# A change to a kernel

A Trainium2 kernel in Tile for eight cores. Each change is traced through the code before it is run; then its result is given, and at the end why.

## The inputs

From the reference program:

~~~python
kernel_name = 'mk_sandwich_d1_jaxref_r4_41892a'
~~~

The reference program's inputs, by name, type and shape, before any split over the cores:

~~~text
L0_attn_x: bfloat16 [8, 1024, 256]
L0_attn_Wq: bfloat16 [16, 256, 64]
L0_attn_Wk: bfloat16 [16, 256, 64]
L0_attn_Wv: bfloat16 [16, 256, 64]
L0_attn_Wp: bfloat16 [1024, 256]
L0_attn_bp: bfloat16 [256]
L0_attn_rel_table: bfloat16 [33, 16]
L0_ffn_W_r: bfloat16 [256, 256]
L0_ffn_W_k: bfloat16 [256, 256]
L0_ffn_W_v: bfloat16 [256, 256]
L0_ffn_mu_r: bfloat16 [256]
L0_ffn_mu_k: bfloat16 [256]
~~~

## The kernel

This version passes the check below.

~~~python
import concourse.bass as bass
from concourse import mybir
from concourse.libnrt import (
    PhysicalAddress,
    get_fabric,
    logical_to_physical_core_id,
)
from concourse.kernels.custom_comms.mesh import tile_mesh_allgather_device
from concourse.masks import make_identity
BF = mybir.dt.bfloat16
F32 = mybir.dt.float32
ALU = mybir.AluOpType
ACTF = mybir.ActivationFunctionType
ET = mybir.EngineType
PSUM = bass.MemoryType.PSUM
DRAM = bass.MemoryType.DRAM
T, C, H, D, NB = 1024, 256, 16, 64, 33
NCH = 4
LW = 272
MW = 144
EPS = 1e-5
R_LO, R_HI = 1e-30, 1e25
N_ARMS = 256
def input_shard_spec():
    return {"L0_attn_x": (("core_a", "core_b", "hbm"), None, None)}
def _peer(arm, rank):
    log = arm.logical - arm.logical % 8 + rank
    return PhysicalAddress.from_phys(
        logical_to_physical_core_id(log, arm.node_id_4), node_id=arm.node_id_4
    )
def kernel(tc, ins, outs):
    nc = tc.nc
    x_d = ins["L0_attn_x"]
    out_d = outs[0]
    from contextlib import ExitStack
    with ExitStack() as es:
        const = es.enter_context(tc.tile_pool(name="const", bufs=1))
        work = es.enter_context(tc.tile_pool(name="work", bufs=2))
        small = es.enter_context(tc.tile_pool(name="small", bufs=4))
        dram = es.enter_context(tc.tile_pool(name="dram", bufs=1, space=DRAM))
        psM = es.enter_context(tc.tile_pool(name="psM", bufs=3, space=PSUM))
        es2 = es.enter_context(ExitStack())
        ppool = es2.enter_context(tc.tile_pool(name="ppool", bufs=12))
        psS = es2.enter_context(tc.tile_pool(name="psS", bufs=5, space=PSUM))
        x_sb = const.tile([128, 8, C], BF, name="x_sb")
        wq_n = const.tile([128, H, 2, D], BF, name="wq_n")
        wk0_n = const.tile([128, H, 2, D], BF, name="wk0_n")
        wq = const.tile([128, 2, H * D], BF, name="wq")
        wk = const.tile([128, 2, H * D], BF, name="wk")
        wv = const.tile([128, H, 2, D], BF, name="wv")
        wp = const.tile([128, 8, C], BF, name="wp")
        wr_n = const.tile([128, 2, C], BF, name="wr_n")
        wk_n = const.tile([128, 2, C], BF, name="wk_n")
        wv_n = const.tile([128, 2, C], BF, name="wv_n")
        mu = const.tile([128, 2, 2], BF, name="mu")
        bprow = const.tile([128, C], BF, name="bprow")
        onescol = const.tile([128, 1], BF, name="onescol")
        onesrow = const.tile([128, 128], BF, name="onesrow")
        ident = const.tile([128, 128], BF, name="ident")
        xT = const.tile([128, 2, T], BF, name="xT")
        qk = const.tile([128, 8, 2, T], BF, name="qk")
        va = const.tile([128, 8, H, D + 1], BF, name="va")
        tabT = const.tile([H, NB], BF, name="tabT")
        negt0 = const.tile([H, 1], F32, name="negt0")
        lrow = const.tile([H, LW], BF, name="lrow")
        mask = const.tile([128, H, MW], BF, name="mask")
        ldram = dram.tile([H, LW], BF, name="ldram")
        mhalf = const.tile([128, 2], F32, name="mhalf")
        xT2 = const.tile([128, 2, T + 1], BF, name="xT2")
        wrT = const.tile([128, 2, 2, C], BF, name="wrT")
        wkT = const.tile([128, 2, 2, C], BF, name="wkT")
        wvT = const.tile([128, 2, C], BF, name="wvT")
        rinv = const.tile([128, 8, H], F32, name="rinv")
        y_out = const.tile([128, 8, C], BF, name="y_out")
        fcol = const.tile([1, 16], F32, name="fcol")
        flags = const.tile([1, 8, 16], F32, name="flags")
        fl_i = const.tile([1, 1], mybir.dt.int32, name="fl_i")
        recv = [
            const.tile([128, 8, 2, C], BF, name=f"recv{i}") for i in range(NCH)
        ]
        xv = x_d[:, :, :].rearrange("b (n p) c -> p (b n) c", p=128)
        def wview(nm, h0, h1):
            return ins[nm][h0:h1, :, :].rearrange("h (p i) d -> p h (i d)", i=2)
        nc.sync.dma_start(out=x_sb[:, 0:2, :], in_=xv[:, 0:2, :])
        for h0 in (0, 8):
            for eng, dst, nm in (
                (nc.scalar, wq_n, "L0_attn_Wq"),
                (nc.sync, wk0_n, "L0_attn_Wk"),
            ):
                eng.dma_start(
                    out=dst[:, h0 : h0 + 8].rearrange("p h i d -> p h (i d)"),
                    in_=wview(nm, h0, h0 + 8),
                )
        nc.sync.dma_start(
            out=tabT[:],
            in_=ins["L0_attn_rel_table"][:, :].rearrange("b h -> h b"),
            allow_slow_non_contiguous=True,
        )
        nc.sync.dma_start(
            out=wv[:].rearrange("p h i d -> p h (i d)"), in_=wview("L0_attn_Wv", 0, H)
        )
        for i in range(1, NCH):
            nc.sync.dma_start(out=x_sb[:, 2 * i : 2 * i + 2, :], in_=xv[:, 2 * i : 2 * i + 2, :])
        for t, nm in ((wr_n, "L0_ffn_W_r"), (wk_n, "L0_ffn_W_k"), (wv_n, "L0_ffn_W_v")):
            nc.sync.dma_start(out=t[:], in_=ins[nm][:, :].rearrange("(k p) c -> p k c", p=128))
        for j, nm in enumerate(("L0_ffn_mu_r", "L0_ffn_mu_k")):
            nc.sync.dma_start(
                out=mu[:, j, :],
                in_=ins[nm][:].rearrange("(i p) -> p i", p=128),
                allow_slow_non_contiguous=True,
            )
        nc.sync.dma_start(
            out=wp[:], in_=ins["L0_attn_Wp"][:, :].rearrange("(k p) c -> p k c", p=128)
        )
        make_identity(nc, ident[:])
        nc.gpsimd.memset(mhalf[:], -0.5)
        for h0 in (0, 8):
            for src, dst in ((wq_n, wq), (wk0_n, wk)):
                for c in range(2):
                    eng = nc.scalar.copy if c else nc.vector.tensor_copy
                    eng(
                        out=dst[:, c, D * h0 : D * h0 + 512].rearrange(
                            "p (h d) -> p h d", d=D
                        ),
                        in_=src[:, h0 : h0 + 8, c, :],
                    )
        nc.gpsimd.memset(bprow[:], 0.0)
        nc.gpsimd.memset(onescol[:], 1.0)
        nc.gpsimd.memset(fcol[:], 0.0)
        nc.gpsimd.memset(onesrow[:], 0.0)
        nc.gpsimd.memset(onesrow[0:1, :], 1.0)
        nc.sync.dma_start(out=bprow[0:1, :], in_=ins["L0_attn_bp"][:].unsqueeze(0))
        nc.gpsimd.memset(va[:, :, :, D : D + 1], 1.0)
        nc.gpsimd.memset(xT2[:, :, 0:1], 0.0)
        nc.gpsimd.memset(lrow[:, 0:127], 0.0)
        nc.gpsimd.memset(lrow[:, 127:LW], 1.0)
        nc.vector.tensor_scalar(
            out=negt0[:], in0=tabT[:, 0:1], scalar1=-1.0, scalar2=None, op0=ALU.mult
        )
        nc.scalar.activation(
            out=lrow[:, 127:143],
            in_=tabT[:, 16:0:-1],
            func=ACTF.Exp,
            bias=negt0[:],
            scale=1.0,
        )
        nc.sync.dma_start(out=ldram[:], in_=lrow[:])
        tgood = const.tile([H, 1], F32, name="tgood")
        tg = const.tile([H, 2, 16], F32, name="tg")
        nc.vector.tensor_scalar(
            out=tg[:, 0, :], in0=lrow[:, 127:143], scalar1=1e-5, scalar2=None, op0=ALU.is_ge
        )
        nc.vector.tensor_scalar(
            out=tg[:, 1, :], in0=lrow[:, 127:143], scalar1=1e5, scalar2=None, op0=ALU.is_le
        )
        nc.vector.tensor_reduce(
            out=tgood[:], in_=tg[:], op=ALU.min, axis=mybir.AxisListType.XY
        )
        lap = ldram[:]
        toep = bass.AP(lap.tensor, lap.offset, [[1, 128], [LW, H], [1, MW]])
        mrev = const.tile([128, H, MW], BF, name="mrev")
        nc.sync.dma_start(out=mrev[:], in_=toep)
        flip = const.tile([128, 128], BF, name="flip")
        nc.gpsimd.memset(flip[:], 0.0)
        nc.gpsimd.affine_select(
            out=flip[:],
            in_=flip[:],
            compare_op=ALU.not_equal,
            fill=1.0,
            base=-127,
            pattern=[[1, 128]],
            channel_multiplier=1,
        )
        mflat = mask[:].rearrange("p h w -> p (h w)")
        rflat = mrev[:].rearrange("p h w -> p (h w)")
        def maskunit(o):
            n = min(512, H * MW - o)
            ps = psM.tile([128, 512], F32, tag="m", name="mps")
            nc.tensor.matmul(
                ps[:, 0:n], lhsT=flip[:], rhs=rflat[:, o : o + n], start=True, stop=True
            )
            nc.scalar.copy(out=mflat[:, o : o + n], in_=ps[:, 0:n])
        def rstd_of(mv, n, tag):
            v = small.tile([128, n], F32, tag=f"ve{tag}", name="ve")
            nc.gpsimd.tensor_scalar(
                out=v[:], in0=mv[:, :, 1], scalar1=EPS, scalar2=None, op0=ALU.add
            )
            r = small.tile([128, n], F32, tag=f"rs{tag}", name="rs")
            nc.gpsimd.tensor_tensor(out=r[:], in0=v[:], in1=mhalf[:, 0:n], op=ALU.pow)
            return r
        def stats(src, n, tag):
            mv = small.tile([128, n, 2], F32, tag=f"mv{tag}", name="mv")
            for j in range(n):
                st = small.tile([128, 6], F32, tag=f"st{tag}", name="st")
                nc.vector.bn_stats(out=st[:], in_=src[:, j, :])
                nc.vector.bn_aggr(out=mv[:, j, :], in_=st[:])
            return mv
        def ln1(i):
            mv = stats(x_sb[:, 2 * i : 2 * i + 2, :], 2, "a")
            r = rstd_of(mv, 2, "a")
            xh = work.tile([128, 2, C], BF, tag="xh", name="xh")
            for j in range(2):
                nc.vector.tensor_scalar(
                    out=xh[:, j, :],
                    in0=x_sb[:, 2 * i + j, :],
                    scalar1=mv[:, j, 0:1],
                    scalar2=r[:, j : j + 1],
                    op0=ALU.subtract,
                    op1=ALU.mult,
                )
            pt = psM.tile([128, 2, 2, 128], BF, tag="m", name="pt")
            for c in range(2):
                for j in range(2):
                    nc.tensor.transpose(pt[:, c, j, :], xh[:, j, c::2], ident[:])
            nc.vector.tensor_copy(
                xT[:, :, 256 * i : 256 * i + 256],
                pt[:].rearrange("p c j t -> p c (j t)"),
            )
        def qkproj(p, i):
            ps = psM.tile([128, 2, 256], F32, tag="m", name="qkps")
            for w, wt in enumerate((wq, wk)):
                for c in range(2):
                    nc.tensor.matmul(
                        ps[:, w, :],
                        lhsT=wt[:, c, 128 * p : 128 * p + 128],
                        rhs=xT[:, c, 256 * i : 256 * i + 256],
                        start=(c == 0),
                        stop=(c == 1),
                    )
            nc.vector.tensor_copy(qk[:, p, :, 256 * i : 256 * i + 256], ps[:])
        def vproj(n, half):
            ps = psM.tile([128, 8, D], F32, tag="m", name="vps")
            for c in range(2):
                nc.tensor.matmul(
                    ps[:],
                    lhsT=xT[:, c, 128 * n : 128 * n + 128],
                    rhs=wv[:, 8 * half : 8 * half + 8, c, :],
                    start=(c == 0),
                    stop=(c == 1),
                )
            nc.vector.tensor_copy(va[:, n, 8 * half : 8 * half + 8, 0:D], ps[:])
        P = {}
        def scores(p, i, t):
            diag = t == i
            w = 384 if diag else 512
            ps = [psS.tile([128, 512], F32, tag="s", name="sps") for _ in range(2)]
            q0 = 256 * i
            for b in range(2):
                s = 2 * t + b
                qs = q0 + (128 if diag and b == 1 else 0)
                n = q0 + 256 - qs
                o = 256 * b
                for h in range(2):
                    nc.tensor.matmul(
                        ps[h][:, o : o + n],
                        lhsT=qk[64 * h : 64 * h + 64, p, 1, 128 * s : 128 * s + 128],
                        rhs=qk[64 * h : 64 * h + 64, p, 0, qs : qs + n],
                        start=True,
                        stop=True,
                    )
            pt = ppool.tile([128, 2, 512], BF, tag="P", name="P")
            for h in range(2):
                nc.scalar.activation(
                    out=pt[:, h, 0:w], in_=ps[h][:, 0:w], func=ACTF.Exp, scale=0.125
                )
            if diag:
                nc.gpsimd.tensor_tensor(
                    out=pt[:, :, 0:MW],
                    in0=pt[:, :, 0:MW],
                    in1=mask[:, 2 * p : 2 * p + 2, :],
                    op=ALU.mult,
                )
                nc.gpsimd.tensor_tensor(
                    out=pt[:, :, 256:384],
                    in0=pt[:, :, 256:384],
                    in1=mask[:, 2 * p : 2 * p + 2, 0:128],
                    op=ALU.mult,
                )
            elif t == i - 1:
                nc.gpsimd.tensor_tensor(
                    out=pt[96:128, :, 256:272],
                    in0=pt[96:128, :, 256:272],
                    in1=mask[96:128, 2 * p : 2 * p + 2, 128:144],
                    op=ALU.mult,
                )
            P[p, i, t] = pt
        OSB = {}
        def pv(p, i):
            if p == 0:
                OSB[i] = work.tile([128, 2, H, D], BF, tag="osb", name="o_sb")
            o_sb = OSB[i]
            acc = psM.tile([128, 2, 2, D + 1], F32, tag="m", name="acc")
            for j in range(2):
                qn = 2 * i + j
                for h in range(2):
                    for s in range(qn + 1):
                        pt = P[p, i, s // 2]
                        if s // 2 == i:
                            o = 128 * j if s % 2 == 0 else 256
                        else:
                            o = 256 * (s % 2) + 128 * j
                        nc.tensor.matmul(
                            acc[:, j, h, :],
                            lhsT=pt[:, h, o : o + 128],
                            rhs=va[:, s, 2 * p + h, :],
                            start=(s == 0),
                            stop=(s == qn),
                        )
            ri = rinv[:, 2 * i : 2 * i + 2, 2 * p : 2 * p + 2]
            nc.vector.reciprocal(out=ri, in_=acc[:, :, :, D])
            nc.vector.tensor_tensor(
                out=o_sb[:, :, 2 * p : 2 * p + 2, :],
                in0=acc[:, :, :, 0:D],
                in1=ri.unsqueeze(3).to_broadcast([128, 2, 2, D]),
                op=ALU.mult,
            )
        OT = {}
        def otrans(n):
            pt = psM.tile([128, 8, 128], BF, tag="m", name="otps")
            for k in range(8):
                nc.tensor.transpose(
                    pt[:, k, :],
                    OSB[n // 2][:, n % 2, 2 * k : 2 * k + 2, :].rearrange("p h d -> p (h d)"),
                    ident[:],
                )
            ot = work.tile([128, 8, 128], BF, tag="ot", name="ot")
            nc.vector.tensor_copy(ot[:], pt[:])
            OT[n] = ot
        X1 = {}
        XH2 = {}
        KA, TH = {}, {}
        def ypart(i):
            yp = psM.tile([128, 2, C], F32, tag="m", name="yp")
            for j in range(2):
                nc.tensor.matmul(
                    yp[:, j, :], lhsT=onesrow[:], rhs=bprow[:], start=True, stop=False
                )
                for k in range(8):
                    nc.tensor.matmul(
                        yp[:, j, :],
                        lhsT=OT[2 * i + j][:, k, :],
                        rhs=wp[:, k, :],
                        start=False,
                        stop=(k == 7),
                    )
            mv = stats(yp, 2, "b")
            r = rstd_of(mv, 2, "b")
            x1 = work.tile([128, 2, C], F32, tag="x1", name="x1")
            for j in range(2):
                nc.vector.tensor_scalar(
                    out=x1[:, j, :],
                    in0=yp[:, j, :],
                    scalar1=mv[:, j, 0:1],
                    scalar2=r[:, j : j + 1],
                    op0=ALU.subtract,
                    op1=ALU.mult,
                )
            nc.vector.tensor_tensor(
                out=x1[:], in0=x1[:], in1=x_sb[:, 2 * i : 2 * i + 2, :], op=ALU.add
            )
            X1[i] = x1
            mv2 = stats(x1, 2, "c")
            r2 = rstd_of(mv2, 2, "c")
            xh = work.tile([128, 2, C], BF, tag="xh2", name="xh2")
            for j in range(2):
                nc.vector.tensor_scalar(
                    out=xh[:, j, :],
                    in0=x1[:, j, :],
                    scalar1=mv2[:, j, 0:1],
                    scalar2=r2[:, j : j + 1],
                    op0=ALU.subtract,
                    op1=ALU.mult,
                )
            XH2[i] = xh
        def x2trans(i):
            xh = XH2[i]
            pt = psM.tile([128, 2, 2, 128], BF, tag="m", name="pt2")
            for c in range(2):
                for j in range(2):
                    nc.tensor.transpose(
                        pt[:, c, j, :], xh[:, j, 128 * c : 128 * c + 128], ident[:]
                    )
            nc.vector.tensor_copy(
                xT2[:, :, 1 + 256 * i : 257 + 256 * i],
                pt[:].rearrange("p c j t -> p c (j t)"),
            )
        def ffnprep(which):
            for nw, (src, dst) in ((which, ((wr_n, wrT), (wk_n, wkT), (wv_n, wvT))[which]),):
                pt = psM.tile([128, 2, 2, 128], BF, tag="m", name="wtps")
                for c in range(2):
                    for k in range(2):
                        nc.tensor.transpose(
                            pt[:, c, k, :], src[:, k, 128 * c : 128 * c + 128], ident[:]
                        )
                v = pt[:].rearrange("p c k t -> p c (k t)")
                if nw == 2:
                    nc.vector.tensor_copy(dst[:], v)
                else:
                    for c in range(2):
                        nc.vector.tensor_scalar(
                            out=dst[:, 0, c, :],
                            in0=v[:, c, :],
                            scalar1=mu[:, nw, c : c + 1],
                            scalar2=None,
                            op0=ALU.mult,
                        )
                        nc.vector.tensor_tensor(
                            out=dst[:, 1, c, :],
                            in0=v[:, c, :],
                            in1=dst[:, 0, c, :],
                            op=ALU.subtract,
                        )
        def ffn_k(i):
            kp = psM.tile([128, 2, 256], F32, tag="m", name="kp")
            for dt_ in range(2):
                n = 0
                for sh in range(2):
                    for c in range(2):
                        nc.tensor.matmul(
                            kp[:, dt_, :],
                            lhsT=wkT[:, sh, c, 128 * dt_ : 128 * dt_ + 128],
                            rhs=xT2[:, c, 256 * i + 1 - sh : 256 * i + 257 - sh],
                            start=(n == 0),
                            stop=(n == 3),
                        )
                        n += 1
            ka = work.tile([128, 2, 256], BF, tag="ka", name="ka")
            nc.vector.tensor_scalar(
                out=ka[:], in0=kp[:], scalar1=0.0, scalar2=None, op0=ALU.max
            )
            ka2 = work.tile([128, 2, 256], BF, tag="ka2", name="ka2")
            nc.vector.tensor_tensor(out=ka2[:], in0=ka[:], in1=kp[:], op=ALU.mult)
            KA[i] = ka2
        def ffn_r(i):
            rp = psM.tile([128, 2, C], F32, tag="m", name="rp")
            for j in range(2):
                n = 0
                t0 = 256 * i + 128 * j
                for sh in range(2):
                    for c in range(2):
                        nc.tensor.matmul(
                            rp[:, j, :],
                            lhsT=xT2[:, c, t0 + 1 - sh : t0 + 129 - sh],
                            rhs=wrT[:, sh, c, :],
                            start=(n == 0),
                            stop=(n == 3),
                        )
                        n += 1
            th = work.tile([128, 2, C], F32, tag="th", name="th")
            nc.scalar.activation(out=th[:], in_=rp[:], func=ACTF.Tanh, scale=0.5)
            TH[i] = th
        def ffn_v(i):
            ka2, th = KA[i], TH[i]
            vp = psM.tile([128, 2, C], F32, tag="m", name="vp")
            for j in range(2):
                for c in range(2):
                    nc.tensor.matmul(
                        vp[:, j, :],
                        lhsT=ka2[:, c, 128 * j : 128 * j + 128],
                        rhs=wvT[:, c, :],
                        start=(c == 0),
                        stop=(c == 1),
                    )
            z = work.tile([128, 2, C], F32, tag="z", name="z")
            nc.vector.scalar_tensor_tensor(
                out=z[:], in0=th[:], scalar=1.0, in1=vp[:], op0=ALU.add, op1=ALU.mult
            )
            mv = stats(z, 2, "d")
            v4 = small.tile([128, 2], F32, tag="v4", name="v4")
            nc.gpsimd.tensor_scalar(
                out=v4[:], in0=mv[:, :, 1], scalar1=4 * EPS, scalar2=None, op0=ALU.add
            )
            r = small.tile([128, 2], F32, tag="r4", name="r4")
            nc.gpsimd.tensor_tensor(out=r[:], in0=v4[:], in1=mhalf[:], op=ALU.pow)
            for j in range(2):
                nc.vector.tensor_scalar(
                    out=z[:, j, :],
                    in0=z[:, j, :],
                    scalar1=mv[:, j, 0:1],
                    scalar2=r[:, j : j + 1],
                    op0=ALU.subtract,
                    op1=ALU.mult,
                )
            nc.vector.tensor_tensor(
                out=y_out[:, 2 * i : 2 * i + 2, :], in0=z[:], in1=X1[i][:], op=ALU.add
            )
        ov = out_d[:, :, :].rearrange("r (n p) c -> p r n c", p=128)
        def gather(cc, i):
            for arm in tc.SwitchCoreId([ET.Pool, ET.SP], n=N_ARMS):
                rank = arm.logical % 8
                tgt = _peer(arm, 0)
                if rank:
                    mask_e = get_fabric().get_dma_mask(
                        arm.pa.rid, int(arm.pa.se_id), tgt.rid, int(tgt.se_id)
                    )
                    cc.remote_dma(
                        recv[i][:, rank, :, :],
                        y_out[:, 2 * i : 2 * i + 2, :],
                        remote_sem=cc.sems[i],
                        pid=tgt.pnc,
                        routing_id=tgt.rid,
                        dma_engine_mask=mask_e,
                    )
                else:
                    cc.wait_entry_barrier(synchronizes=[recv[i][:]])
                    tot = 0
                    for rr in range(1, 8):
                        pa = _peer(arm, rr)
                        tot += (
                            get_fabric()
                            .get_dma_mask(pa.rid, int(pa.se_id), tgt.rid, int(tgt.se_id))
                            .bit_count()
                        )
                    nc.sync.dma_start(
                        out=ov[:, 0, 2 * i : 2 * i + 2, :],
                        in_=y_out[:, 2 * i : 2 * i + 2, :],
                    )
                    cc.wait_inc(cc.sems[i], tot, acquire=[recv[i][:]])
                    for j in range(2):
                        nc.sync.dma_start(
                            out=ov[:, 1:8, 2 * i + j, :], in_=recv[i][:, 1:8, j, :]
                        )
        def schedule():
            carry = []
            for i in range(NCH):
                tiles = [(p, t) for p in range(8) for t in range(i + 1)]
                bursts = [tiles[k : k + 2] for k in range(0, len(tiles), 2)]
                nb = len(bursts)
                slots = [[] for _ in range(nb + 2)]
                for k, f in enumerate(carry):
                    slots[k // 2].append(f)
                for p in range(8):
                    b = (p * (i + 1) + i) // 2 + 2
                    slots[min(b, nb + 1)].append(lambda p=p, i=i: pv(p, i))
                fill = []
                if i == 0:
                    fill += [lambda: vproj(0, 0), lambda: vproj(0, 1)]
                    fill += [lambda: vproj(1, 0), lambda: vproj(1, 1)]
                if i + 1 < NCH:
                    fill += [lambda p=p, i=i: qkproj(p, i + 1) for p in range(8)]
                    fill += [
                        lambda n=n, h=h: vproj(n, h)
                        for n in (2 * i + 2, 2 * i + 3)
                        for h in range(2)
                    ]
                for k, f in enumerate(fill):
                    slots[k * nb // len(fill)].append(f)
                if i == 0:
                    for k in range(3):
                        slots[k].append(lambda k=k: ffnprep(k))
                if i:
                    j = i - 1
                    seq = [
                        (0, lambda j=j: otrans(2 * j)),
                        (0, lambda j=j: otrans(2 * j + 1)),
                        (1, lambda j=j: ypart(j)),
                        (4, lambda j=j: x2trans(j)),
                        (5, lambda j=j: ffn_k(j)),
                        (5, lambda j=j: ffn_r(j)),
                        (6, lambda j=j: ffn_v(j)),
                        (7, lambda j=j: ("gather", j)),
                    ]
                    for k, f in seq:
                        slots[2 + k if i > 1 else min(2 + k, 7)].append(f)
                for k in range(nb):
                    for p, t in bursts[k]:
                        yield lambda p=p, t=t, i=i: scores(p, i, t)
                    yield from slots[k]
                carry = slots[nb] + slots[nb + 1]
            yield from carry
            j = NCH - 1
            yield lambda: otrans(2 * j)
            yield lambda: otrans(2 * j + 1)
            yield lambda: ypart(j)
            yield lambda: ("flag", 0)
            yield lambda: x2trans(j)
            yield lambda: ffn_k(j)
            yield lambda: ffn_r(j)
            yield lambda: ffn_v(j)
            yield lambda: ("gather", j)
        def flag_send(cc):
            g1 = small.tile([128, 8 * H], F32, tag="g1", name="g1")
            rv = rinv[:].rearrange("p n h -> p (n h)")
            nc.gpsimd.tensor_scalar(
                out=g1[:], in0=rv, scalar1=R_LO, scalar2=None, op0=ALU.is_ge
            )
            g2 = small.tile([128, 8 * H], F32, tag="g2", name="g2")
            nc.gpsimd.tensor_scalar(
                out=g2[:], in0=rv, scalar1=R_HI, scalar2=None, op0=ALU.is_le
            )
            g3 = small.tile([128, 8 * H], F32, tag="g3", name="g3")
            nc.gpsimd.tensor_tensor(out=g3[:], in0=g1[:], in1=g2[:], op=ALU.mult)
            gm = small.tile([128, 2], F32, tag="gm", name="gm")
            nc.vector.tensor_reduce(
                out=gm[:, 0:1], in_=g3[:], op=ALU.min, axis=mybir.AxisListType.X
            )
            nc.vector.memset(gm[:, 1:2], 0.0)
            nc.vector.tensor_tensor(out=gm[0:H, 1:2], in0=tgood[:], in1=tgood[:], op=ALU.mult)
            gb = small.tile([128, 2], BF, tag="gb", name="gb")
            nc.vector.tensor_copy(gb[:], gm[:])
            fp = psM.tile([1, 2], F32, tag="m", name="fp")
            nc.tensor.matmul(fp[:], lhsT=onescol[:], rhs=gb[:], start=True, stop=True)
            nc.vector.tensor_copy(fcol[:, 0:2], fp[:])
            cc.remote_dma_broadcast_einops(
                flags[:], fcol[:], remote_sem=cc.sems[NCH], repeat="R p f -> S p R f"
            )
        def flag_recv(cc):
            cc.wait_inc(cc.sems[NCH], 16, acquire=[flags[:]])
            f1 = small.tile([1, 1], F32, tag="f1", name="f1")
            nc.vector.tensor_reduce(
                out=f1[:], in_=flags[:, :, 0:2], op=ALU.add, axis=mybir.AxisListType.XY
            )
            nc.vector.tensor_scalar(
                out=fl_i[:], in0=f1[:], scalar1=8.0 * (128 + H), scalar2=None, op0=ALU.is_lt
            )
        def exact_path():
            with ExitStack() as e3:
                sw = e3.enter_context(tc.tile_pool(name="sw", bufs=1))
                sq = e3.enter_context(tc.tile_pool(name="sq", bufs=1, space=PSUM))
                d2 = e3.enter_context(tc.tile_pool(name="d2", bufs=1, space=DRAM))
                grow = sw.tile([H, 384], F32, name="grow")
                gd = d2.tile([H, 384], F32, name="gd")
                nc.gpsimd.memset(grow[:, 0:127], -1e30)
                nc.gpsimd.memset(grow[:, 127:384], 0.0)
                nc.vector.tensor_scalar(
                    out=grow[:, 127:143],
                    in0=tabT[:, 16:0:-1],
                    scalar1=negt0[:],
                    scalar2=None,
                    op0=ALU.add,
                )
                nc.sync.dma_start(out=gd[:], in_=grow[:])
                ga = gd[:]
                for n in range(8):
                    nk = 128 * (n + 1)
                    osb = OSB[n // 2] if n % 2 else work.tile(
                        [128, 2, H, D], BF, tag="osb", name="o_sb"
                    )
                    OSB[n // 2] = osb
                    for h in range(H):
                        p, b0 = h // 2, 64 * (h % 2)
                        tp = sw.tile([128, 256], F32, tag="tp", name="tp")
                        nc.sync.dma_start(
                            out=tp[:],
                            in_=bass.AP(ga.tensor, ga.offset + 384 * h, [[1, 128], [1, 256]]),
                        )
                        ps = sq.tile([128, T], F32, tag="xs", name="xs")
                        for k0 in range(0, nk, 512):
                            k1 = min(nk, k0 + 512)
                            nc.tensor.matmul(
                                ps[:, k0:k1],
                                lhsT=qk[b0 : b0 + 64, p, 0, 128 * n : 128 * n + 128],
                                rhs=qk[b0 : b0 + 64, p, 1, k0:k1],
                                start=True,
                                stop=True,
                            )
                        sb = sw.tile([128, T], F32, tag="sb", name="sb")
                        nc.scalar.mul(sb[:, 0:nk], ps[:, 0:nk], 0.125)
                        for b in range(min(2, n + 1)):
                            k0 = nk - 128 * (b + 1)
                            nc.vector.tensor_tensor(
                                out=sb[:, k0 : k0 + 128],
                                in0=sb[:, k0 : k0 + 128],
                                in1=tp[:, 128 * b : 128 * b + 128][:, ::-1],
                                op=ALU.add,
                            )
                        mx = small.tile([128, 1], F32, tag="xmx", name="xmx")
                        nc.vector.tensor_reduce(
                            out=mx[:], in_=sb[:, 0:nk], op=ALU.max, axis=mybir.AxisListType.X
                        )
                        nc.vector.tensor_scalar(
                            out=mx[:], in0=mx[:], scalar1=-1.0, scalar2=None, op0=ALU.mult
                        )
                        pe = sw.tile([128, T], BF, tag="pe", name="pe")
                        rs = small.tile([128, 1], F32, tag="xrs", name="xrs")
                        nc.scalar.activation(
                            out=pe[:, 0:nk], in_=sb[:, 0:nk], func=ACTF.Exp, bias=mx[:], scale=1.0
                        )
                        nc.vector.tensor_reduce(
                            out=rs[:], in_=pe[:, 0:nk], op=ALU.add, axis=mybir.AxisListType.X
                        )
                        nc.vector.reciprocal(out=rs[:], in_=rs[:])
                        tq = sq.tile([128, 8, 128], BF, tag="xt", name="xt")
                        for s in range(n + 1):
                            nc.tensor.transpose(
                                tq[:, s, :], pe[:, 128 * s : 128 * s + 128], ident[:]
                            )
                        pT = sw.tile([128, 8, 128], BF, tag="pT", name="pT")
                        nc.vector.tensor_copy(pT[:, 0 : n + 1, :], tq[:, 0 : n + 1, :])
                        acc = sq.tile([128, D], F32, tag="xa", name="xa")
                        for s in range(n + 1):
                            nc.tensor.matmul(
                                acc[:],
                                lhsT=pT[:, s, :],
                                rhs=va[:, s, h, 0:D],
                                start=(s == 0),
                                stop=(s == n),
                            )
                        nc.vector.tensor_scalar(
                            out=osb[:, n % 2, h, :],
                            in0=acc[:],
                            scalar1=rs[:],
                            scalar2=None,
                            op0=ALU.mult,
                        )
                    otrans(n)
                    if n % 2:
                        i = n // 2
                        ypart(i)
                        x2trans(i)
                        ffn_k(i)
                        ffn_r(i)
                        ffn_v(i)
                        tile_mesh_allgather_device(
                            tc,
                            recv[i][:].rearrange("p r n c -> p r (n c)"),
                            y_out[:, 2 * i : 2 * i + 2, :].rearrange("p n c -> p (n c)"),
                            "R p f -> S p R f",
                            replica_groups=[list(range(8))],
                        )
                        for j in range(2):
                            nc.sync.dma_start(
                                out=ov[:, :, 2 * i + j, :], in_=recv[i][:, :, j, :]
                            )
        with tc.collective(
            replica_groups=[list(range(8))],
            shared_outs=[t[:] for t in recv] + [flags[:]],
            sems=NCH + 1,
        ) as cc:
            with tc.manual_schedule(engines={ET.PE, ET.Activation}):
                for i in range(2):
                    ln1(i)
                for p in range(8):
                    qkproj(p, 0)
                for o in range(0, H * MW, 512):
                    maskunit(o)
                for i in range(2, NCH):
                    ln1(i)
                for f in schedule():
                    g = f()
                    if g is not None and g[0] == "flag":
                        flag_send(cc)
                    elif g is not None:
                        if g[1] == NCH - 1:
                            flag_recv(cc)
                        gather(cc, g[1])
        es2.close()
        bad = nc.values_load(
            fl_i[:], skip_runtime_bounds_check_because="only compared with zero"
        )
        with tc.If(bad != 0):
            exact_path()
~~~

## The check

Each version is built for the chip and then run in the instruction-level simulator with its race detector on. The run must end, and the outputs must be finite and agree with the reference within bounds. A version can fail by a data race, a semaphore race, a deadlock, NaN or inf, wrong values, a read of memory that it has not written, or a refusal by the build. The simulator fills memory that was never written with NaN and refuses most reads of bytes that still belong to an earlier tile. Tile gives a tile its slot at its first write; tiles of one tag take their slots in the order in which the code first writes them, while other ready work may be reordered; a deadlock over slots is found when the kernel is built. The race detector takes semaphore waits and drains, with what follows from them, as order. Queue order serves between TensorE's matmuls and transposes, except in the row-tile case below; on another engine it does not order a compute instruction's write after an earlier compute instruction's read, whatever the distance. It also counts as data races, when nothing orders them, two engines on one PSUM bank and 32-partition quadrant, reads included; two matmuls from different row tiles of one tiling mode into one bank and quadrant; and two Pool instructions in which different Q7 cores both read or both write the same 16 partitions, the cores being counted from each operand's start partition. A wait on an engine's compute instruction covers its earlier compute instructions. Most reads of SBUF or PSUM bytes last written under another tensor's name are refused, padding included.

## Change 1, to the kernel above

~~~diff
--- before.py
+++ after.py
@@ -81,26 +81,30 @@
         xv = x_d[:, :, :].rearrange("b (n p) c -> p (b n) c", p=128)
         def wview(nm, h0, h1):
             return ins[nm][h0:h1, :, :].rearrange("h (p i) d -> p h (i d)", i=2)
-        nc.sync.dma_start(out=x_sb[:, 0:2, :], in_=xv[:, 0:2, :])
-        for h0 in (0, 8):
-            for eng, dst, nm in (
-                (nc.scalar, wq_n, "L0_attn_Wq"),
-                (nc.sync, wk0_n, "L0_attn_Wk"),
-            ):
-                eng.dma_start(
-                    out=dst[:, h0 : h0 + 8].rearrange("p h i d -> p h (i d)"),
-                    in_=wview(nm, h0, h0 + 8),
-                )
+        def load_w(eng, dst, nm, h0, n):
+            eng.dma_start(
+                out=dst[:, h0 : h0 + n].rearrange("p h i d -> p h (i d)"),
+                in_=wview(nm, h0, h0 + n),
+            )
+        def load_x(i):
+            nc.sync.dma_start(out=x_sb[:, 2 * i : 2 * i + 2, :], in_=xv[:, 2 * i : 2 * i + 2, :])
+        load_x(0)
+        load_w(nc.scalar, wq_n, "L0_attn_Wq", 0, 4)
+        load_w(nc.sync, wk0_n, "L0_attn_Wk", 0, 4)
         nc.sync.dma_start(
             out=tabT[:],
             in_=ins["L0_attn_rel_table"][:, :].rearrange("b h -> h b"),
             allow_slow_non_contiguous=True,
         )
-        nc.sync.dma_start(
-            out=wv[:].rearrange("p h i d -> p h (i d)"), in_=wview("L0_attn_Wv", 0, H)
-        )
-        for i in range(1, NCH):
-            nc.sync.dma_start(out=x_sb[:, 2 * i : 2 * i + 2, :], in_=xv[:, 2 * i : 2 * i + 2, :])
+        load_w(nc.scalar, wq_n, "L0_attn_Wq", 4, 4)
+        load_w(nc.sync, wk0_n, "L0_attn_Wk", 4, 4)
+        load_w(nc.sync, wv, "L0_attn_Wv", 0, 8)
+        load_x(1)
+        load_w(nc.sync, wq_n, "L0_attn_Wq", 8, 8)
+        load_w(nc.sync, wk0_n, "L0_attn_Wk", 8, 8)
+        load_w(nc.sync, wv, "L0_attn_Wv", 8, 8)
+        load_x(2)
+        load_x(3)
         for t, nm in ((wr_n, "L0_ffn_W_r"), (wk_n, "L0_ffn_W_k"), (wv_n, "L0_ffn_W_v")):
             nc.sync.dma_start(out=t[:], in_=ins[nm][:, :].rearrange("(k p) c -> p k c", p=128))
         for j, nm in enumerate(("L0_ffn_mu_r", "L0_ffn_mu_k")):
@@ -112,54 +116,56 @@
         nc.sync.dma_start(
             out=wp[:], in_=ins["L0_attn_Wp"][:, :].rearrange("(k p) c -> p k c", p=128)
         )
+        warm = const.tile([128, 256], BF, name="warm")
+        nc.vector.memset(warm[:], 0.0)
+        nc.gpsimd.memset(mhalf[:], -0.5)
         make_identity(nc, ident[:])
-        nc.gpsimd.memset(mhalf[:], -0.5)
-        for h0 in (0, 8):
+        nc.gpsimd.memset(onesrow[:], 0.0)
+        nc.gpsimd.memset(onesrow[0:1, :], 1.0)
+        nc.gpsimd.memset(bprow[:], 0.0)
+        nc.sync.dma_start(out=bprow[0:1, :], in_=ins["L0_attn_bp"][:].unsqueeze(0))
+        nc.gpsimd.memset(onescol[:], 1.0)
+        nc.gpsimd.memset(fcol[:], 0.0)
+        nc.gpsimd.memset(va[:, :, :, D : D + 1], 1.0)
+        nc.gpsimd.memset(xT2[:, :, 0:1], 0.0)
+        def relay(h0, n):
             for src, dst in ((wq_n, wq), (wk0_n, wk)):
                 for c in range(2):
-                    eng = nc.scalar.copy if c else nc.vector.tensor_copy
-                    eng(
-                        out=dst[:, c, D * h0 : D * h0 + 512].rearrange(
+                    (nc.scalar.copy if c else nc.vector.tensor_copy)(
+                        out=dst[:, c, D * h0 : D * (h0 + n)].rearrange(
                             "p (h d) -> p h d", d=D
                         ),
-                        in_=src[:, h0 : h0 + 8, c, :],
-                    )
-        nc.gpsimd.memset(bprow[:], 0.0)
-        nc.gpsimd.memset(onescol[:], 1.0)
-        nc.gpsimd.memset(fcol[:], 0.0)
-        nc.gpsimd.memset(onesrow[:], 0.0)
-        nc.gpsimd.memset(onesrow[0:1, :], 1.0)
-        nc.sync.dma_start(out=bprow[0:1, :], in_=ins["L0_attn_bp"][:].unsqueeze(0))
-        nc.gpsimd.memset(va[:, :, :, D : D + 1], 1.0)
-        nc.gpsimd.memset(xT2[:, :, 0:1], 0.0)
+                        in_=src[:, h0 : h0 + n, c, :],
+                    )
+        mrev = const.tile([128, H, MW], BF, name="mrev")
+        tgood = const.tile([H, 1], F32, name="tgood")
+        tg = const.tile([H, 2, 16], F32, name="tg")
         nc.gpsimd.memset(lrow[:, 0:127], 0.0)
         nc.gpsimd.memset(lrow[:, 127:LW], 1.0)
-        nc.vector.tensor_scalar(
-            out=negt0[:], in0=tabT[:, 0:1], scalar1=-1.0, scalar2=None, op0=ALU.mult
-        )
-        nc.scalar.activation(
-            out=lrow[:, 127:143],
-            in_=tabT[:, 16:0:-1],
-            func=ACTF.Exp,
-            bias=negt0[:],
-            scale=1.0,
-        )
-        nc.sync.dma_start(out=ldram[:], in_=lrow[:])
-        tgood = const.tile([H, 1], F32, name="tgood")
-        tg = const.tile([H, 2, 16], F32, name="tg")
-        nc.vector.tensor_scalar(
-            out=tg[:, 0, :], in0=lrow[:, 127:143], scalar1=1e-5, scalar2=None, op0=ALU.is_ge
-        )
-        nc.vector.tensor_scalar(
-            out=tg[:, 1, :], in0=lrow[:, 127:143], scalar1=1e5, scalar2=None, op0=ALU.is_le
-        )
-        nc.vector.tensor_reduce(
-            out=tgood[:], in_=tg[:], op=ALU.min, axis=mybir.AxisListType.XY
-        )
-        lap = ldram[:]
-        toep = bass.AP(lap.tensor, lap.offset, [[1, 128], [LW, H], [1, MW]])
-        mrev = const.tile([128, H, MW], BF, name="mrev")
-        nc.sync.dma_start(out=mrev[:], in_=toep)
+        def toeplitz():
+            nc.vector.tensor_scalar(
+                out=negt0[:], in0=tabT[:, 0:1], scalar1=-1.0, scalar2=None, op0=ALU.mult
+            )
+            nc.scalar.activation(
+                out=lrow[:, 127:143],
+                in_=tabT[:, 16:0:-1],
+                func=ACTF.Exp,
+                bias=negt0[:],
+                scale=1.0,
+            )
+            nc.sync.dma_start(out=ldram[:], in_=lrow[:])
+            nc.vector.tensor_scalar(
+                out=tg[:, 0, :], in0=lrow[:, 127:143], scalar1=1e-5, scalar2=None, op0=ALU.is_ge
+            )
+            nc.vector.tensor_scalar(
+                out=tg[:, 1, :], in0=lrow[:, 127:143], scalar1=1e5, scalar2=None, op0=ALU.is_le
+            )
+            nc.vector.tensor_reduce(
+                out=tgood[:], in_=tg[:], op=ALU.min, axis=mybir.AxisListType.XY
+            )
+            lap = ldram[:]
+            toep = bass.AP(lap.tensor, lap.offset, [[1, 128], [LW, H], [1, MW]])
+            nc.sync.dma_start(out=mrev[:], in_=toep)
         flip = const.tile([128, 128], BF, name="flip")
         nc.gpsimd.memset(flip[:], 0.0)
         nc.gpsimd.affine_select(
@@ -180,12 +186,12 @@
                 ps[:, 0:n], lhsT=flip[:], rhs=rflat[:, o : o + n], start=True, stop=True
             )
             nc.scalar.copy(out=mflat[:, o : o + n], in_=ps[:, 0:n])
-        def rstd_of(mv, n, tag):
+        def rstd_of(mv, n, tag, eps=EPS):
+            r = small.tile([128, n], F32, tag=f"rs{tag}", name="rs")
             v = small.tile([128, n], F32, tag=f"ve{tag}", name="ve")
-            nc.gpsimd.tensor_scalar(
-                out=v[:], in0=mv[:, :, 1], scalar1=EPS, scalar2=None, op0=ALU.add
-            )
-            r = small.tile([128, n], F32, tag=f"rs{tag}", name="rs")
+            nc.vector.tensor_scalar(
+                out=v[:], in0=mv[:, :, 1], scalar1=eps, scalar2=None, op0=ALU.add
+            )
             nc.gpsimd.tensor_tensor(out=r[:], in0=v[:], in1=mhalf[:, 0:n], op=ALU.pow)
             return r
         def stats(src, n, tag):
@@ -200,7 +206,7 @@
             r = rstd_of(mv, 2, "a")
             xh = work.tile([128, 2, C], BF, tag="xh", name="xh")
             for j in range(2):
-                nc.vector.tensor_scalar(
+                (nc.gpsimd if i else nc.vector).tensor_scalar(
                     out=xh[:, j, :],
                     in0=x_sb[:, 2 * i + j, :],
                     scalar1=mv[:, j, 0:1],
@@ -208,6 +214,10 @@
                     op0=ALU.subtract,
                     op1=ALU.mult,
                 )
+            XH[i] = xh
+        XH = {}
+        def x1trans(i):
+            xh = XH[i]
             pt = psM.tile([128, 2, 2, 128], BF, tag="m", name="pt")
             for c in range(2):
                 for j in range(2):
@@ -216,6 +226,8 @@
                 xT[:, :, 256 * i : 256 * i + 256],
                 pt[:].rearrange("p c j t -> p c (j t)"),
             )
+        def evac(out, in_, act):
+            (nc.scalar.copy if act else nc.vector.tensor_copy)(out=out, in_=in_)
         def qkproj(p, i):
             ps = psM.tile([128, 2, 256], F32, tag="m", name="qkps")
             for w, wt in enumerate((wq, wk)):
@@ -227,7 +239,7 @@
                         start=(c == 0),
                         stop=(c == 1),
                     )
-            nc.vector.tensor_copy(qk[:, p, :, 256 * i : 256 * i + 256], ps[:])
+            evac(qk[:, p, :, 256 * i : 256 * i + 256], ps[:], i <= 1 and p % 2 == 0)
         def vproj(n, half):
             ps = psM.tile([128, 8, D], F32, tag="m", name="vps")
             for c in range(2):
@@ -238,7 +250,7 @@
                     start=(c == 0),
                     stop=(c == 1),
                 )
-            nc.vector.tensor_copy(va[:, n, 8 * half : 8 * half + 8, 0:D], ps[:])
+            evac(va[:, n, 8 * half : 8 * half + 8, 0:D], ps[:], n <= 3 and n % 2)
         P = {}
         def scores(p, i, t):
             diag = t == i
@@ -466,12 +478,7 @@
                 out=z[:], in0=th[:], scalar=1.0, in1=vp[:], op0=ALU.add, op1=ALU.mult
             )
             mv = stats(z, 2, "d")
-            v4 = small.tile([128, 2], F32, tag="v4", name="v4")
-            nc.gpsimd.tensor_scalar(
-                out=v4[:], in0=mv[:, :, 1], scalar1=4 * EPS, scalar2=None, op0=ALU.add
-            )
-            r = small.tile([128, 2], F32, tag="r4", name="r4")
-            nc.gpsimd.tensor_tensor(out=r[:], in0=v4[:], in1=mhalf[:], op=ALU.pow)
+            r = rstd_of(mv, 2, "d", 4 * EPS)
             for j in range(2):
                 nc.vector.tensor_scalar(
                     out=z[:, j, :],
@@ -534,8 +541,13 @@
                     slots[min(b, nb + 1)].append(lambda p=p, i=i: pv(p, i))
                 fill = []
                 if i == 0:
-                    fill += [lambda: vproj(0, 0), lambda: vproj(0, 1)]
-                    fill += [lambda: vproj(1, 0), lambda: vproj(1, 1)]
+                    pre0 = [
+                        [lambda: vproj(0, 0), lambda: vproj(1, 0), lambda: ln1(1)],
+                        [lambda: x1trans(1), lambda: relay(8, 8)],
+                        [lambda p=p: qkproj(p, 0) for p in range(4, 8)]
+                        + [lambda o=o: maskunit(o) for o in range(0, H * MW, 512)],
+                        [lambda: vproj(0, 1), lambda: vproj(1, 1)],
+                    ]
                 if i + 1 < NCH:
                     fill += [lambda p=p, i=i: qkproj(p, i + 1) for p in range(8)]
                     fill += [
@@ -543,11 +555,18 @@
                         for n in (2 * i + 2, 2 * i + 3)
                         for h in range(2)
                     ]
-                for k, f in enumerate(fill):
-                    slots[k * nb // len(fill)].append(f)
                 if i == 0:
-                    for k in range(3):
-                        slots[k].append(lambda k=k: ffnprep(k))
+                    for k in range(nb):
+                        slots[k] = pre0[k] + slots[k]
+                    fill += [lambda: ln1(2), lambda: x1trans(2)]
+                    fill += [lambda k=k: ffnprep(k) for k in range(3)]
+                    for k, f in enumerate(fill):
+                        slots[2 + k * (nb - 2) // len(fill)].append(f)
+                else:
+                    if i == 1:
+                        fill = [lambda: ln1(3)] + fill[:2] + [lambda: x1trans(3)] + fill[2:]
+                    for k, f in enumerate(fill):
+                        slots[k * nb // len(fill)].append(f)
                 if i:
                     j = i - 1
                     seq = [
@@ -728,14 +747,19 @@
             sems=NCH + 1,
         ) as cc:
             with tc.manual_schedule(engines={ET.PE, ET.Activation}):
-                for i in range(2):
-                    ln1(i)
-                for p in range(8):
+                wps = psS.tile([128, 512], F32, tag="s", name="wps")
+                for k in range(14):
+                    nc.tensor.matmul(
+                        wps[:, 0:256], lhsT=warm[:, 0:128], rhs=warm[:], start=True, stop=True
+                    )
+                with tc.manual_schedule():
+                    ln1(0)
+                    relay(0, 4)
+                    x1trans(0)
+                    toeplitz()
+                    relay(4, 4)
+                for p in range(4):
                     qkproj(p, 0)
-                for o in range(0, H * MW, 512):
-                    maskunit(o)
-                for i in range(2, NCH):
-                    ln1(i)
                 for f in schedule():
                     g = f()
                     if g is not None and g[0] == "flag":
~~~

### Trace

1. Diff in order.
 - Loads: `load_w`/`load_x` split the Wq, Wk and Wv loads by heads 0-3, 4-7 and 8-15 (Wv in halves) into `wq_n`, `wk0_n`, `wv`, and x into `x_sb`.
 - Set-up: new const tile `warm`; Pool memsets reordered; head copies become `relay(h0, n)`; the table work becomes `toeplitz()`; `mrev`, `tgood`, `tg` are named earlier.
 - `rstd_of`: the add moves to VectorE and gains `eps`.
 - `ln1`: normalise on Pool when i > 0; transposes split off as `x1trans`; dictionary `XH`.
 - `evac`: some PSUM copies move to ScalarE.
 - `ffn_v`: tags `v4`/`r4` become `ved`/`rsd`.
 - `schedule()`: `pre0` and a new fill for i = 0; `ln1(3)`/`x1trans(3)` for i = 1.
 - Main: `wps` in psS with 14 matmuls, a nested `manual_schedule`, `qkproj(p, 0)` for p 0..3 only; the `maskunit` loop and the other `ln1` calls are gone from here.

2. Loads. Do the pieces cover each tile? Wq: (0,4), (4,4), (8,8), which is heads 0..15; Wk the same; Wv (0,8), (8,8); x 0, 1, 2, 3. `wview(nm, h0, h0 + n)` has n heads and `dst[:, h0 : h0 + n]` the same. All covered.

3. Set-up. `warm` is 512 bytes per partition and is written by `nc.vector.memset(warm[:], 0.0)` before the matmuls read `warm[:, 0:128]` and `warm[:]`. `mhalf` is still set before any `rstd_of`. `lrow` columns 0..126 and 127..271 are set by the two memsets before `toeplitz()` overwrites 127..142. `onesrow` and `bprow` keep their zero fill before the row-0 write. Nothing is lost.

4. `relay`. For (0,4), `dst[:, c, 0:256]` viewed as 4 x 64 takes `src[:, 0:4, c, :]`; for (4,4), columns 256..511; for (8,8), columns 512..1023. Main calls the first two, and `pre0[1]` the third. `qkproj(p)` reads columns 128p..128p+127, so p 0..3 needs 0..511 and p 4..7 needs 512..1023. The widths match.

5. `rstd_of`. The handle `r` is created before `v`, but its first write is still the `pow`, after `v` is written, and the tags differ. The operands of both engines are SBUF fp32, so Pool touches no PSUM. In `ln1` Pool reads `x_sb`, `mv` and `r` with [128,1] scalars and writes `xh`, all SBUF, from partition 0, so each Q7 core stays on its own 16 partitions. `XH` is assigned before any call. Tag `xh` has two slots: the `ln1(2)` write waits for the `x1trans(0)` reads, which were issued long before. This holds.

6. `evac`. ScalarE reads one PSUM bank of fp32 and writes bf16 to SBUF; this is allowed. Each `ps` tile is read by one engine, so no second reader meets it on its bank.

7. `wps`. Shape [128, 512] fp32 is one bank of psS, and the 14 matmuls all write columns 0..255 in TensorE order. Nothing reads it, and tag `s` has 5 slots. The first `sps` tiles take other slots or wait for TensorE alone. Harmless.

8. Now `schedule()` for i = 0. `tiles` is (0,0) .. (7,0), eight entries; `bursts` are p = 0,1; 2,3; 4,5; 6,7; nb = 4, and `slots` has 6 lists. The fill holds 8 `qkproj(p, 1)`, 4 `vproj`, `ln1(2)`, `x1trans(2)`, 3 `ffnprep`: 17 entries. Index `2 + k * 2 // 17` gives 2 for k 0..8 and 3 for k 9..16. `x1trans(1)` sits in slot 1, before `qkproj(0, 1)`. The pv calls for p = 0,1 land in slot 2, p = 2,3 in slot 3, and p = 4..7 in the carry. `vproj(0, 0)` and `vproj(1, 0)` are in slot 0, and the second halves at the head of slot 3. The `va` reads are served.

9. Are the `qk` reads of `scores` served too? The emission lines are unchanged: `for p, t in bursts[k]: yield lambda ...: scores(p, i, t)`, then `yield from slots[k]`. So a burst precedes the slot of the same number. Order by hand:
 - main: `qkproj(0..3, 0)`
 - scores 0, 1; slot 0: `vproj(0, 0)`, `vproj(1, 0)`, `ln1(1)`
 - scores 2, 3; slot 1: `x1trans(1)`, `relay(8, 8)`
 - scores 4, 5; slot 2: `qkproj(4..7, 0)`, the `maskunit` calls, then pv and fill
 - scores 6, 7; slot 3.
 `scores(4, 0, 0)` reads `qk[64 * h : 64 * h + 64, p, 1, ...]` with p = 4, columns 0..255. The only earlier writes to `qk` are p = 0..3, columns 0..255. The writer of p = 4 is traced later in slot 2. PE is under `manual_schedule`, so the score matmul precedes the projection matmuls on its queue. Tile takes dependencies from the traced order, which makes the later copy a write after the read. The bytes are unwritten at the read. The same goes for p = 5.

10. Who writes `mask` before its first read? `scores(0, 0, 0)` has t == i, so `diag` holds and Pool runs `in1=mask[:, 2 * p : 2 * p + 2, :]` on heads 0, 1. The only writer is `nc.scalar.copy(out=mflat[:, o : o + n], ...)` in `maskunit`. There are H * MW = 2304 columns, so o = 0, 512, 1024, 1536, 2048: five calls, all in slot 2. The removed loop `for o in range(0, H * MW, 512): maskunit(o)` stood before the schedule and used to serve this read. `toeplitz()` fills only `mrev`. Hence `scores` 0..5 multiply by a mask that nothing has written, six tiles out of eight for i = 0. The const tile `mask` has at that point not even had its first write.

11. Could some order rescue it? `schedule()` is a generator and main runs `g = f()` one by one, so the trace order is the yield order. A Pool read traced before the ScalarE write gets no wait on it; the write waits for the read instead. `manual_schedule` also fixes ScalarE: the `maskunit` copies follow the Exp calls of scores 0..5. No rescue exists.

12. Remaining places. For i = 1, fill is `ln1(3)`, two `qkproj(p, 2)`, `x1trans(3)`, and the rest; `xT` for block 2 came from `x1trans(2)` in the i = 0 fill, and block 3 is first needed for i = 2. `exact_path` calls none of the altered prologue. `rstd_of(mv, 2, "d", 4 * EPS)` equals the removed lines.

13. Weighing. Two unwritten reads are certain on every schedule: `mask` in the first scores, met first, and `qk` for p = 4, 5. Neither is an unordered pair; each is a read traced before its only writer. The forecast is a read of never-written memory. Since `mask` is read before the write that would give it a slot, a stop of the builder over that tile is possible instead, by refusal or cycle; the printed lines do not decide this, so it ranks lower. NaN further on would be only the consequence.

Verdict before the run: it reads memory that it has not written, or goes out of bounds (chance of passing: 3 in 100).

### Result

The version read memory that it had not written, or went out of bounds.

~~~text
concourse.bass_interp.WorkerFailure: Worker process crashed during simulation: 1 (exit code 1), 2 (exit code 1), 3 (exit code 1), 4 (exit code 1), 5 (exit code 1), 6 (exit code 1), 7 (exit code 1), 8 (exit code 1)
Worker 1 raised RuntimeError: Attempt to read data for sbuf tensor mask_135 (id: 27) accessed memory that's uninitialized
(The other workers' errors are in this exception's `raised`, and on stderr.)
~~~

## Trying a fix

Step 10 found it: `mask_135` (id 27) on Worker 1 is `mask`, read by `scores(0, 0, 0)` while every `maskunit` waits in `pre0[2]`. Step 9's `qk` read has the same slip. Both producers must be traced before their first burst.

~~~diff
--- before.py
+++ after.py
@@ -544,7 +544,7 @@
                     pre0 = [
                         [lambda: vproj(0, 0), lambda: vproj(1, 0), lambda: ln1(1)],
-                        [lambda: x1trans(1), lambda: relay(8, 8)],
-                        [lambda p=p: qkproj(p, 0) for p in range(4, 8)]
-                        + [lambda o=o: maskunit(o) for o in range(0, H * MW, 512)],
+                        [lambda: x1trans(1), lambda: relay(8, 8)]
+                        + [lambda p=p: qkproj(p, 0) for p in range(4, 8)],
+                        [],
                         [lambda: vproj(0, 1), lambda: vproj(1, 1)],
                     ]
@@ -761,4 +761,6 @@
                 for p in range(4):
                     qkproj(p, 0)
+                for o in range(0, H * MW, 512):
+                    maskunit(o)
                 for f in schedule():
                     g = f()
~~~

All 2304 mask columns are now written before the first burst, and `qkproj(4..7, 0)` follows `relay(8, 8)` in slot 1, ahead of scores 4 and 5. `pre0` keeps four lists for nb = 4. PSUM tiles are still produced and drained in trace order, so no slot cycle is expected, and no tile is added. The remaining risk is a race in the moved Pool or ScalarE work that the early stop hid. Chance of passing: 87 in 100.

The patched version passed the check.

The pass confirms the patched trace order as a whole; the version was not run on a chip, and neither hunk was tested alone. It cures both early reads. It gives up the deferral of the `maskunit` calls into slot 2, which is more order than the first burst needs: heads 0 to 3 end at column 575, inside the first two of five units, so later units could sit in slots 0 to 2.

## Why change 1 failed

The deciding rule is the check's refusal of a read of memory that was never written, and the message reports such a read of `mask`. The code gives the reason: the read is traced before its writer, so it gets no wait on it. Before the change, the `maskunit` loop and `for p in range(8)` over `qkproj(p, 0)` stood ahead of `schedule()`. On a chip (not run) the code alone shows harm: six score tiles would be multiplied by leftover SBUF bytes.

The trace in hindsight. The forecast was right and by the true cause: step 10, on the emission order set out in steps 8 and 9. Steps 8, 9 and 11 hold. Step 10 holds on `mask`, but its "fills only `mrev`" is false, since `toeplitz()` also writes `negt0`, `lrow`, `ldram`, `tg` and `tgood`, though never `mask`.

The result settles step 13's doubt: the builder did not stop over `mask`; the program was built and failed in simulation. The second fault, `qk` for p = 4, 5, is named by no printed message, but the code shows it. The patched version removes both reads in one run, so that run does not show the `qk` fault separately.

To carry over. When a change moves producers from before a generated schedule into its slots, list the yield order by hand and check, for each read, that the writers of the very bytes it reads are yielded before it. An earlier write to another part of the same tile does not serve, as `qk` shows. Here the burst comes before the slot of the same number.
